# Separate weighted-row buffers and earlier row loads in the aggregation stage

A Trainium2 kernel in raw Bass, reviewed for correctness before it was run.

## The reference

~~~python
import numpy as np
import jax
import jax.numpy as jnp
def _softmax(x, axis=-1):
    return jax.nn.softmax(x, axis=axis)
def _gelu(x):
    return jax.nn.gelu(x, approximate=True)
def _silu(x):
    return jax.nn.silu(x)
def _sigmoid(x):
    return jax.nn.sigmoid(x)
def _layernorm(x, axis=-1, eps=1e-05):
    m = jnp.mean(x, axis=axis, keepdims=True)
    v = jnp.var(x, axis=axis, keepdims=True)
    return (x - m) / jnp.sqrt(v + eps)
def _scatter_add(tgt, idx, src, axis=0):
    return tgt.at[idx].add(src)
def _segment_sum(src, seg, n):
    return jax.ops.segment_sum(src, seg, n)
kernel_name = 'mk_gnn_resnorm_d1_gnn_r8_62e729'
def setup_inputs(seed: int=0):
    np.random.seed(seed)
    _w = jnp.asarray
    def _rec_inputs():
        import jax
        import jax.numpy as jnp
        _gk = jax.random.key(seed)
        x = 7.22e-05 + 1 * jax.random.normal(jax.random.fold_in(_gk, 1), (6250, 256), jnp.float32)
        src = jax.random.randint(jax.random.fold_in(_gk, 2), (200000,), 0, 6250, jnp.int32)
        dst = jnp.minimum((6250 * jax.random.uniform(jax.random.fold_in(_gk, 3), (200000,)) ** 2.0).astype(jnp.int32), 49999)
        _o = jnp.argsort(dst, stable=True)
        src = src[_o]
        dst = dst[_o]
        edge_attr_5 = jax.random.uniform(jax.random.fold_in(_gk, 11), (200000, 5), jnp.float32, 0.0, 99.9996)
        node_type_19 = jax.random.randint(jax.random.fold_in(_gk, 13), (6250,), 0, 19, jnp.int32)
        return (x, src, dst, edge_attr_5, node_type_19)
    x, src, dst, edge_attr_5, node_type_19 = _rec_inputs()
    def _L0_gnn_setup():
        import jax, jax.numpy as jnp
        import numpy as np
        N = 4096
        E = 16384
        IN = 256
        OUT = 256
        TD = 32
        H = 4
        T = 19
        PROJ = OUT - 2 * TD
        DK = (OUT - TD) // H
        SQRT_DK = float(np.sqrt(DK))
        LN_EPS = 1e-05
        def time_emb(t, w, b):
            return jnp.cos(jnp.log(t + 1.0)[:, None] * w[None, :] + b[None, :])
        def typed_linear(x, W, b, node_type):
            out = jnp.zeros((x.shape[0], W.shape[2]), x.dtype)
            for t in range(W.shape[0]):
                out = jnp.where((node_type == t)[:, None], x @ W[t] + b[t], out)
            return out
        def seg_softmax(att, idx, n):
            m = jax.ops.segment_max(att, idx, num_segments=n)
            e = jnp.exp(att - m[idx])
            s = jax.ops.segment_sum(e, idx, num_segments=n)
            return e / (s[idx] + 1e-16)
        key = jax.random.key(seed)
        ks = jax.random.split(key, 8)
        x = jax.random.normal(ks[0], (N, IN), jnp.float32)
        node_type = jax.random.randint(ks[1], (N,), 0, T, jnp.int32)
        edge_index = jax.random.randint(ks[2], (2, E), 0, N, jnp.int32)
        times = jax.random.uniform(ks[3], (E, 3), jnp.float32, 0.0, 100.0)
        edge_attr = jnp.concatenate([times, node_type[edge_index[0]][:, None].astype(jnp.float32), node_type[edge_index[1]][:, None].astype(jnp.float32)], axis=1)
        s = 0.02
        Wk = jax.random.normal(ks[4], (T, IN, PROJ), jnp.float32) * s
        Wq = jax.random.normal(ks[5], (T, IN, PROJ), jnp.float32) * s
        Wv = jax.random.normal(ks[6], (T, IN, PROJ), jnp.float32) * s
        bk = jnp.zeros((T, PROJ), jnp.float32)
        bq = jnp.zeros((T, PROJ), jnp.float32)
        bv = jnp.zeros((T, PROJ), jnp.float32)
        Wa = jax.random.normal(ks[7], (T, 2 * OUT, IN), jnp.float32) * s
        ba = jnp.zeros((T, IN), jnp.float32)
        gamma = jnp.ones((T, IN), jnp.float32)
        beta = jnp.zeros((T, IN), jnp.float32)
        w_time = jnp.asarray(1.0 / 10 ** np.linspace(0, 1.5, TD), jnp.float32)
        b_time = jnp.zeros((TD,), jnp.float32)
        return dict(x=x, node_type=node_type, edge_index=edge_index, edge_attr=edge_attr, Wk=Wk, bk=bk, Wq=Wq, bq=bq, Wv=Wv, bv=bv, Wa=Wa, ba=ba, gamma=gamma, beta=beta, w_time=w_time, b_time=b_time)
    _L0_gnn_all = _L0_gnn_setup()
    _L0_gnn_in = {k: v for k, v in _L0_gnn_all.items() if k in ('Wk', 'bk', 'Wq', 'bq', 'Wv', 'bv', 'Wa', 'ba', 'gamma', 'beta', 'w_time', 'b_time')}
    del _L0_gnn_all
    return {'x': x, 'src': src, 'dst': dst, 'edge_attr_5': edge_attr_5, 'node_type_19': node_type_19, 'L0_gnn_Wk': _L0_gnn_in['Wk'], 'L0_gnn_bk': _L0_gnn_in['bk'], 'L0_gnn_Wq': _L0_gnn_in['Wq'], 'L0_gnn_bq': _L0_gnn_in['bq'], 'L0_gnn_Wv': _L0_gnn_in['Wv'], 'L0_gnn_bv': _L0_gnn_in['bv'], 'L0_gnn_Wa': _L0_gnn_in['Wa'], 'L0_gnn_ba': _L0_gnn_in['ba'], 'L0_gnn_gamma': _L0_gnn_in['gamma'], 'L0_gnn_beta': _L0_gnn_in['beta'], 'L0_gnn_w_time': _L0_gnn_in['w_time'], 'L0_gnn_b_time': _L0_gnn_in['b_time']}
def reference(x, src, dst, edge_attr_5, node_type_19, L0_gnn_Wk, L0_gnn_bk, L0_gnn_Wq, L0_gnn_bq, L0_gnn_Wv, L0_gnn_bv, L0_gnn_Wa, L0_gnn_ba, L0_gnn_gamma, L0_gnn_beta, L0_gnn_w_time, L0_gnn_b_time):
    import jax
    import jax.numpy as jnp
    def _L0_gnn_ref(x, node_type, edge_index, edge_attr, Wk, bk, Wq, bq, Wv, bv, Wa, ba, gamma, beta, w_time, b_time):
        import jax, jax.numpy as jnp
        import numpy as np
        N = 4096
        E = 16384
        IN = 256
        OUT = 256
        TD = 32
        H = 4
        T = 19
        PROJ = OUT - 2 * TD
        DK = (OUT - TD) // H
        SQRT_DK = float(np.sqrt(DK))
        LN_EPS = 1e-05
        def time_emb(t, w, b):
            return jnp.cos(jnp.log(t + 1.0)[:, None] * w[None, :] + b[None, :])
        def typed_linear(x, W, b, node_type):
            out = jnp.zeros((x.shape[0], W.shape[2]), x.dtype)
            for t in range(W.shape[0]):
                out = jnp.where((node_type == t)[:, None], x @ W[t] + b[t], out)
            return out
        def seg_softmax(att, idx, n):
            m = jax.ops.segment_max(att, idx, num_segments=n)
            e = jnp.exp(att - m[idx])
            s = jax.ops.segment_sum(e, idx, num_segments=n)
            return e / (s[idx] + 1e-16)
        row, col = (edge_index[0], edge_index[1])
        n = x.shape[0]
        K = typed_linear(x, Wk, bk, node_type)
        Q = typed_linear(x, Wq, bq, node_type)
        V = typed_linear(x, Wv, bv, node_type)
        e0 = time_emb(edge_attr[:, 0], w_time, b_time)
        e1 = time_emb(edge_attr[:, 1], w_time, b_time)
        e2 = time_emb(edge_attr[:, 2], w_time, b_time)
        def edge_msgs(Kn, Qn, Vn, ek, eq):
            k = jnp.concatenate([Kn, ek], axis=1).reshape(-1, H, DK)
            q = jnp.concatenate([Qn, eq], axis=1).reshape(-1, H, DK)
            att = jnp.einsum('ehd,ed->eh', k, q.sum(axis=1)) / SQRT_DK
            v = jnp.concatenate([Vn, ek], axis=1).reshape(-1, H, DK)
            return (att, v)
        att, v = edge_msgs(K[row], Q[col], V[row], e1, e2)
        att_i, v_i = edge_msgs(K[col], Q[row], V[col], e2, e1)
        att = seg_softmax(att, col, n)
        att_i = seg_softmax(att_i, row, n)
        res = (v * att[:, :, None]).reshape(-1, H * DK)
        res = jnp.concatenate([res, e0], axis=1)
        res_i = (v_i * att_i[:, :, None]).reshape(-1, H * DK)
        res_i = jnp.concatenate([res_i, e0], axis=1)
        agg = jax.ops.segment_sum(res, col, num_segments=n) + jax.ops.segment_sum(res_i, row, num_segments=n)
        h = jnp.concatenate([agg, agg], axis=1)
        o = typed_linear(h, Wa, ba, node_type)
        y = o + x
        mu = y.mean(axis=-1, keepdims=True)
        var = y.var(axis=-1, keepdims=True)
        yn = (y - mu) / jnp.sqrt(var + LN_EPS)
        return yn * gamma[node_type] + beta[node_type]
    edge_index = jnp.stack([src, dst])
    x = _layernorm(x + _L0_gnn_ref(x, node_type_19, edge_index, edge_attr_5, L0_gnn_Wk, L0_gnn_bk, L0_gnn_Wq, L0_gnn_bq, L0_gnn_Wv, L0_gnn_bv, L0_gnn_Wa, L0_gnn_ba, L0_gnn_gamma, L0_gnn_beta, L0_gnn_w_time, L0_gnn_b_time), axis=-1)
    return x
_drawn_inputs = setup_inputs
def setup_inputs(seed=0):
    import zlib
    import numpy as np
    out = dict(_drawn_inputs(seed))
    spreads = {'L0_gnn_bk': (0.0, 0.8),
     'L0_gnn_bq': (0.0, 0.8),
     'L0_gnn_bv': (0.0, 0.8),
     'L0_gnn_ba': (0.0, 0.8),
     'L0_gnn_gamma': (1.0, 0.2),
     'L0_gnn_beta': (0.0, 0.1),
     'L0_gnn_b_time': (0.0, 0.1)}
    factors = {'L0_gnn_Wk': 8.0, 'L0_gnn_Wq': 8.0, 'L0_gnn_Wv': 8.0}
    for name, (base, spread) in spreads.items():
        noise = np.random.default_rng([zlib.crc32(name.encode()), seed]).standard_normal(out[name].shape)
        drawn = base * np.exp(spread * noise) if base else spread * noise
        out[name] = jnp.asarray(drawn.astype(out[name].dtype))
    for name, factor in factors.items():
        out[name] = (out[name] * factor).astype(out[name].dtype)
    return out
~~~

## The kernel before

This version passed the check below.

Parts that the change does not touch are left out, as marked.

~~~python
import math
from contextlib import ExitStack
import numpy as np
import concourse.bass as bass
from concourse import mybir
F32 = mybir.dt.float32
BF16 = mybir.dt.bfloat16
I32 = mybir.dt.int32
ALU = mybir.AluOpType
ACT = mybir.ActivationFunctionType
AX = mybir.AxisListType.X
P = 128
MAGIC = 12582912.0
LOW = -1.0e38
PAD_LO = 128.0
LN_EPS = 1e-05
class Sizes:
    def __init__(self, x, dst, Wk, Wa, w_time):
        self.N, self.IN = x.shape
        self.E = dst.shape[0]
        self.T, _, self.PROJ = Wk.shape
        self.TD = w_time.shape[0]
# ... lines 23 to 47 left out
def chain(eng, sem, base=0):
# ... lines 49 to 53 left out
    return link, n
def bc(ap, axis, count):
    shape = list(ap.shape)
    shape.insert(axis, count)
    return ap.unsqueeze(axis).broadcast_to(shape)
class Scope:
# ... lines 60 to 62 left out
    def sb(self, name, shape, dt=F32):
        return self.ctx.enter_context(self.nc.sbuf_tensor(f"{self.tag}_{name}", shape, dt))
    def pb(self, name, shape=(P, 512), dt=F32):
        return self.ctx.enter_context(self.nc.psum_tensor(f"{self.tag}_{name}", list(shape), dt))
    def sem(self, name):
        self.held.append(self.nc.alloc_semaphore(f"{self.tag}_{name}"))
# ... lines 69 to 97 left out
def group_nodes(nc, k, S, ntype, slots):
    T, NO, CN, NTT, N = S.T, S.NO, S.CN, S.NTT, S.N
    RN = N - CN * P
    per = 512 // NO
    parts = [(t, min(t + per, T)) for t in range(0, T, per)]
    with ExitStack() as ctx:
# ... lines 104 to 124 left out
        NIN = 16 * ((CN > 0) + (RN > 0))
# ... lines 126 to 160 left out
        def _(dve):
# ... lines 162 to 166 left out
            link(nc.vector.tensor_scalar(inval[:], ty[:], float(T), float(1 << 20), ALU.is_ge, ALU.mult))
            nc.vector.tensor_tensor(one[:], bc(ty[:], 1, T), bc(k.ramp[:, 0:T], 2, NO), ALU.is_equal).then_inc(s_one, 1)
            dve.wait_ge(s_sum, 1)
            for n, (a, b) in enumerate(parts):
# ... lines 171 to 212 left out
def project(nc, k, S, x, Wk, bk, Wq, bq, Wv, bv, table, qtable):
    H, DK, PROJ, T, KC, B, NBT, N, IN = S.H, S.DK, S.PROJ, S.T, S.KC, S.B, S.NBT, S.N, S.IN
    TAIL = PROJ - (H - 1) * DK
    WN = 2 * PROJ + DK
    with ExitStack() as ctx:
        s = Scope(nc, ctx, "proj")
        W = s.sb("W", [P, KC, T, WN])
# ... lines 220 to 234 left out
        def _(sp):
            for c in range(KC):
                r = slice(c * P, (c + 1) * P)
                sp.dma_start(Wqr[:, c, :, :], Wq[:, r, :].rearrange("t p n -> p t n")).then_inc(s_w, 16)
                sp.dma_start(W[:, c, :, 0:PROJ], Wv[:, r, :].rearrange("t p n -> p t n")).then_inc(s_w, 16)
                sp.dma_start(W[:, c, :, PROJ:2 * PROJ], Wk[:, r, :].rearrange("t p n -> p t n")).then_inc(s_w, 16)
            sp.dma_start(bias[:, :, 0:PROJ], bv.unsqueeze(0)).then_inc(s_w, 16)
            sp.dma_start(bias[:, :, PROJ:2 * PROJ], bk.unsqueeze(0)).then_inc(s_w, 16)
            sp.dma_start(bqr[:], bq.unsqueeze(0)).then_inc(s_w, 16)
            for h in range(2):
                sp.wait_ge(s_sc[h], 32 * B * (NBT // 2))
            if S.NO > 1:
                sp.dma_start(k.qs[:, 0:(S.NO - 1) * DK].rearrange("p (o f) -> p o f", f=DK),
                             qtable[0:(S.NO - 1) * P, :].rearrange("(o p) f -> p o f", p=P)).then_inc(s_q, 16)
            sp.dma_start(k.qs[0:S.LAST, (S.NO - 1) * DK:S.NO * DK], qtable[(S.NO - 1) * P:N, :]).then_inc(s_q, 16)
            sp.wait_ge(s_q, 32 if S.NO > 1 else 16)
        @block.gpsimd
# ... lines 252 to 273 left out
        def _(dve):
            link, _ = chain(dve, s_dve)
            dve.wait_ge(s_w, 16 * (3 * KC + 3))
            for to, of in ((W, Wqr), (bias, bqr)):
                lead = [slice(None)] * (len(of.shape) - 1)
# ... lines 279 to 284 left out
                link(nc.vector.tensor_tensor(o(0, TAIL), o(0, TAIL), q(3 * DK, PROJ), ALU.add))
            nc.vector.memset(k.qs[:, (S.NO - 1) * DK:S.NO * DK], 0.0).then_inc(s_wq, 1)
        @block.tensor
        def _(pe):
            pe.wait_ge(s_wq, 1)
            def body(n, h, turn, more):
# ... lines 291 to 299 left out
                for j in range(B):
# ... lines 301 to 306 left out
                    nc.tensor.matmul(pP[j][:, 0:WN], k.ones[0:1, :], bias[:].rearrange("p t n -> p (t n)")[:, bass.ds(types[j] * WN, WN)],
                                     start=False, stop=True).then_inc(s_p, 1)
            in_turns(pe, NBT, body)
        @block.scalar
        def _(act):
            def stage(n, h, turn):
                act.wait_ge(s_sc[h], 32 * B * turn)
                nc.scalar.activation(idx[h][:], k.nodes[:, bass.ds(n * B, B)], ACT.Copy).then_inc(s_idx, 1)
            def body(n, h, turn, more):
                if more:
                    stage(n + 1, 1 - h, turn + h)
                for j in range(2):
                    act.wait_ge(s_xT, 2 * n + j + 1)
                    act.wait_ge(s_p, n * B)
                    nc.scalar.activation(xT[:, 2 * j:2 * j + 2, :], pT[j][:], ACT.Copy).then_inc(s_xTc, 1)
                act.wait_ge(s_sc[h], 32 * B * turn)
                for j in range(B):
                    act.wait_ge(s_p, n * B + j + 1)
                    last = nc.scalar.activation(kv[h][:, j, :], pP[j][:, 0:WN], ACT.Copy)
                last.then_inc(s_kv, 1)
# ... lines 327 to 333 left out
def sort_edges(nc, k, S, src, dst, edge_attr, recs):
    CT, CE, REST, SG, NO, NT, REC = S.CT, S.CE, S.REST, S.SG, S.NO, S.NT, S.REC
    NG = CT // SG
# ... lines 337 to 351 left out
def count_owners(nc, k, S, src, dst, edge_attr, recs, raw, own, piece, ea, inval, ramp_hi, oh_lo, oh_hi, tri, sel, base):
    CT, CE, REST, SG, NO, NT, REC = S.CT, S.CE, S.REST, S.SG, S.NO, S.NT, S.REC
    NG = CT // SG
    TC = -(-NT // 4)
    assert TC <= 512
    with ExitStack() as ctx:
# ... lines 358 to 405 left out
        def _(dve):
# ... lines 407 to 420 left out
            with dve.Fori(0, NG // 2) as i:
                for par in range(2):
                    dve.wait_ge(s_h, 2 * i + par)
                    one_hots(nc, S, k, oh_lo, oh_hi, piece, ramp_hi, par, (2 * i + par) * SG).then_inc(s_oh, 1)
            dve.wait_ge(s_h, NG + 1)
            nc.vector.tensor_copy(hs[:, 0, :], pH[0][:, 0:NO])
# ... lines 427 to 447 left out
        def _(pe):
# ... lines 449 to 451 left out
            with pe.Fori(0, NG // 2) as i:
                for par in range(2):
                    pe.wait_ge(s_oh, 2 * i + par + 1)
                    for d in range(2):
                        for t in range(SG):
# ... lines 457 to 468 left out
def place_edges(nc, k, S, recs, raw, own, piece, ea, inval, ramp_hi, oh_lo, oh_hi, tri, sel, base):
    CT, SG, NO, NT, REC = S.CT, S.SG, S.NO, S.NT, S.REC
    NG, Q = CT // SG, S.SG // 4
    with ExitStack() as ctx:
# ... lines 473 to 499 left out
        def _(act):
            act.wait_ge(s_addr, 1)
            for d in range(2):
                act.wait_ge(s_cnt[d], 1)
                nc.scalar.activation(cur[:, d, :], pC[d][:, 0:NO], ACT.Copy).then_inc(s_cur[d], 1)
            with act.Fori(0, NG // 2) as i:
                for par in range(2):
# ... lines 507 to 510 left out
                    nc.scalar.activation(own_g[:, par], own[:, :, bass.ds(g * SG, SG)], ACT.Copy)
                    nc.scalar.activation(piece_g[:, par, 0:4 * SG].rearrange("p (d a t) -> p d a t", d=2, a=2), piece[:, :, :, bass.ds(g * SG, SG)], ACT.Copy).then_inc(s_stage, 1)
                    for d in range(2):
                        e = ea[:, bass.ds(g * SG, SG), :]
# ... lines 515 to 521 left out
                    act.wait_ge(s_rowp, g + 1)
                    nc.scalar.activation(rows[:], pT[0:64, 0, :], ACT.Copy).then_inc(s_rows, 1)
                    for q in range(Q):
                        n = Q * g + q
                        act.wait_ge(s_tps, n + 1)
                        nc.scalar.activation(t_lo[:], pT[:], ACT.Copy).then_inc(s_tlo, 1)
                        for t in range(4):
                            for d in range(2):
                                act.wait_ge(s_cnt[d], 4 * n + t + 2)
                                nc.scalar.activation(cur[:, d, :], pC[d][:, 0:NO], ACT.Copy).then_inc(s_cur[d], 1)
        @block.tensor
        def _(pe):
            for d in range(2):
                nc.tensor.matmul(pC[d][:, 0:NO], k.ident[:], base[:, d, :], start=True, stop=True).then_inc(s_cnt[d], 1)
            with pe.Fori(0, NG // 2) as i:
                for par in range(2):
# ... lines 538 to 541 left out
                    pe.wait_ge(s_rows, g + 1)
                    pe.wait_ge(s_oh, g + 1)
                    for q in range(Q):
                        n = Q * g + q
# ... lines 546 to 566 left out
        def _(dve):
            nc.vector.memset(piece_g[:], 0.0).then_inc(s_addr, 1)
            nc.vector.memset(slot[:], 0.0).then_inc(s_selr, 1)
            PER = 2 * 5
            with dve.Fori(0, NG // 2) as i:
                link, n_link = chain(dve, s_link, i * PER)
                for par in range(2):
                    g = 2 * i + par
                    dve.wait_ge(s_l, Q * g)
                    one_hots(nc, S, k, oh_lo, oh_hi, piece, ramp_hi, par, g * SG).then_inc(s_oh, 1)
                    dve.wait_ge(s_stage, 2 * g + 1)
                    for q in range(Q):
# ... lines 579 to 588 left out
                        nc.vector.tensor_tensor(prod[:, q % 2].rearrange("p (t d) o -> p t d o", d=2),
                                                pL[q % 2][:, 0:8 * NO].rearrange("p (t d o) -> p t d o", t=4, d=2),
                                                oh_hi[:, par, :, :, 4 * q:4 * q + 4].rearrange("p d o t -> p t d o"),
                                                ALU.mult).then_inc(s_selr, 1)
                        dve.wait_ge(s_selr, n + 2)
                        last = nc.vector.tensor_reduce(found[:, par, :, 4 * q:4 * q + 4].rearrange("p d t -> p t d"),
# ... lines 595 to 618 left out
def gather(nc, k, S, d, rec_d, table, spill, keys, att_d, w_time, b_time, other=None):
    NT, G, DK, PROJ, TD, H, REC, VW, ROW, NB = S.NT, S.G, S.DK, S.PROJ, S.TD, S.H, S.REC, S.VW, S.ROW, S.NB
    F3 = 3 * TD
    HF = G // 2 * F3
    QC = DK - TD
    with ExitStack() as ctx:
# ... lines 625 to 635 left out
        with ExitStack() as ctx2:
# ... lines 637 to 651 left out
            def _(act):
                for n, bs in enumerate(loads):
                    act.wait_ge(s_t, n + 1)
                    if n >= 2:
                        act.wait_ge(s_o, 16 * (n - 1))
                    nc.scalar.activation(attT[:, n % 2, 0:len(bs), :], pA[n % 2][:, 0:len(bs), :], ACT.Copy).then_inc(s_c, 1)
            @block.sync
            def _(sp):
# ... lines 660 to 666 left out
def prepare(nc, k, S, s, d, rec_d, keys, w_time, b_time, blk, wb, bq, att):
    NT, G, TD, REC, NB = S.NT, S.G, S.TD, S.REC, S.NB
    F3 = 3 * TD
    NK = NB * 32 // P + (NB * 32 % P > 0)
# ... lines 671 to 679 left out
    def _(sp):
        sp.dma_start(rec[:], rec_d.rearrange("(p c) f -> p c f", p=P)).then_inc(s_r, 16)
        sp.dma_start(wb[:, 0:TD], w_time.unsqueeze(0)).then_inc(s_w, 16)
        sp.dma_start(wb[:, TD:2 * TD], b_time.unsqueeze(0)).then_inc(s_w, 16)
        sp.wait_ge(s_blk, 1)
        for t in range(G):
            for word, col in ((0, 1), (1, 0), (2, 2)):
                sp.dma_start(blk[t * REC + word:t * REC + word + 1, t * F3 + col * TD:t * F3 + (col + 1) * TD], wb[:, 0:TD]).then_inc(s_w, 16)
            sp.dma_start(blk[t * REC + 3:t * REC + 4, t * F3:(t + 1) * F3], bq[:]).then_inc(s_w, 16)
        for n in range(NK):
            w = min(P, NB * 32 - n * P)
# ... lines 691 to 695 left out
        sp.wait_ge(s_ko, 16 * NK)
        sp.wait_ge(s_w, 32 + 64 * G)
    @block.vector
    def _(dve):
        link, _ = chain(dve, s_dve)
        link(nc.vector.memset(blk[:], 0.0))
        dve.wait_ge(s_w, 32)
        link(nc.vector.tensor_scalar(wb[:, 0:2 * TD], wb[:, 0:2 * TD], 1.0 / (2 * math.pi), None, ALU.mult))
        nc.vector.tensor_scalar(bq[:].rearrange("p (a b) -> p a b", a=3), bc(wb[:, TD:2 * TD], 1, 3), 0.25, None, ALU.add).then_inc(s_blk, 1)
        link(nc.vector.memset(key[:], -1.0))
        nc.vector.memset(att[:], 0.0)
        dve.wait_ge(s_r, 16)
        link(nc.vector.tensor_copy(key[:, 0:NT], rec[:, :, 3]))
        nc.vector.tensor_scalar(rec[:, :, 3], rec[:, :, 3], 0.0, 1.0, ALU.mult, ALU.add).then_inc(s_key, 1)
        link(nc.vector.tensor_copy(lo_i[:], key[:, 0:NT]))
        link(nc.vector.tensor_scalar(lo_i[:], lo_i[:], P - 1, None, ALU.bitwise_and))
# ... lines 712 to 722 left out
    def _(act):
# ... lines 724 to 726 left out
        for n in range(NK):
            w = min(P, NB * 32 - n * P)
            act.wait_ge(s_t, n + 1)
            nc.scalar.activation(keyT[0:w, n, :], pT[0:w, 0, :], ACT.Copy).then_inc(s_c, 1)
def scores(nc, k, S, s, d, rec_d, table, spill, blk, att, other):
    NT, G, DK, PROJ, TD, H, REC, VW, ROW = S.NT, S.G, S.DK, S.PROJ, S.TD, S.H, S.REC, S.VW, S.ROW
    F3 = 3 * TD
    HG = G // 2
    QC = DK - TD
    NI = NT // (2 * G)
# ... lines 737 to 749 left out
    XT = HG * F3
# ... lines 751 to 779 left out
    def _(pool):
        with pool.Fori(0, NI) as i:
            for h in range(2):
                pool.wait_ge(s_idx, 2 * i + h + 1)
                pool.wait_ge(s_att, 2 * i + h + 1)
                pool.wait_ge(s_v[h], 32 * i)
                pool.sem_inc(s_turn, 1)
                for t in range(G):
# ... lines 788 to 790 left out
    def _(sp):
        def records(n, h):
            sp.dma_start(rec[h][:], rec_v[:, bass.ds(n * G, G), :]).then_inc(s_rec[h], 16)
        def other_rows(n, h):
            sp.wait_ge(s_p, n * HG)
            sp.dma_start(o_row[h][:], other[:, bass.ds(n * G, G), :]).then_inc(s_orow[h], 16)
        def step(n, h, turn, ahead):
# ... lines 798 to 801 left out
            sp.wait_ge(s_g[h], 16 * G * (turn + 1))
            sp.dma_start(spill[:, bass.ds(n * G, G), 0:PROJ], row[h][:, :, 0:PROJ]).then_inc(s_v[h], 16)
            sp.wait_ge(s_sin, n + 1)
            sp.dma_start(spill[:, bass.ds(n * G, G), PROJ:VW], row[h][:, :, 2 * PROJ:ROW]).then_inc(s_v[h], 16)
            if ahead == 2 and other is not None:
                other_rows(n + 2, h)
# ... lines 808 to 813 left out
        for h in range(2):
            sp.wait_ge(s_v[h], 32 * NI)
    @block.scalar
    def _(act):
        def records(n, h, turn):
            act.wait_ge(s_g[h], 16 * G * turn)
            act.wait_ge(s_rec[h], 16 * (turn + 1))
            nc.scalar.activation(idx[h][:], rec[h][:].bitcast(I32)[:, :, 4], ACT.Copy).then_inc(s_idx, 1)
            act.wait_ge(s_lt, n)
            nc.scalar.activation(logs[h][:, 0:G * REC], rec[h][:].rearrange("p t f -> p (t f)"), ACT.Copy).then_inc(s_lg, 1)
        def transposed(n, h):
            act.wait_ge(s_lt, n + 1)
            nc.scalar.activation(logT[h][:], pX[0:G * REC, XT:XT + P], ACT.Copy).then_inc(s_ltc, 1)
            act.wait_ge(s_ot, n + 1)
            act.wait_ge(s_q, n)
            nc.scalar.activation(ohT[h][:], pO[:], ACT.Copy).then_inc(s_otc, 1)
        def whole_turns(n):
            for u in range(2):
                act.wait_ge(s_u[u], n + 1)
                act.wait_ge(s_fr[u], n)
                nc.scalar.activation(turns[:, u], pU[u], ACT.Copy, bias=MAGIC).then_inc(s_tu[u], 1)
        def other_one_hots(n, h):
            nc.scalar.activation(o_neg[h][:], k.lo[1 - d][:, bass.ds(n * G, G)], ACT.Copy, scale=-1.0).then_inc(s_neg, 1)
            act.wait_ge(s_neg, n + 1)
            for t in range(G):
                last = nc.scalar.activation(o_off[:, t, :], k.ramp[:], ACT.Abs, bias=o_neg[h][:, t:t + 1])
            last.then_inc(s_off, 1)
            act.wait_ge(s_off, n + 1)
            act.wait_ge(s_p, n * HG)
            nc.scalar.activation(o_oh[h][:], o_off[:], ACT.Relu, bias=1.0, scale=-1.0).then_inc(s_ooh, 1)
            act.wait_ge(s_ooh, n + 1)
        def step(n, h, turn, ahead):
            act.wait_ge(s_fr[1], n + 1)
            act.wait_ge(s_v[h], 32 * turn)
            act.wait_ge(s_att, n + 1)
            nc.scalar.activation(row[h][:, :, 2 * PROJ:ROW], frac[h][:, :, 0:2 * TD], ACT.Sin, scale=-2 * math.pi)
# ... lines 850 to 867 left out
    def _(pe):
        def transposes(n, h):
            pe.wait_ge(s_lg, n + 1)
            pe.wait_ge(s_fr[0], n)
            nc.tensor.transpose(pX[:, XT:XT + P], logs[h][:], k.ident[:]).then_inc(s_lt, 1)
            pe.wait_ge(s_oh, n + 1)
            pe.wait_ge(s_otc, n)
            for t in range(G):
# ... lines 876 to 883 left out
        def add_up(n, h, q):
            pe.wait_ge(s_add, n * HG + 2 * q + 2)
            for j in (2 * q, 2 * q + 1):
                for t in (2 * j, 2 * j + 1):
                    last = nc.tensor.matmul(pS[q][:, j % 2, :], o_oh[h][:, t, :], o_row[h][:, t, :],
                                            start=(t % 2 == 0), stop=(t % 2 == 1))
                last.then_inc(s_p, 1)
        def step(n, h, turn, ahead):
            _, tiles = nc.values_load_multi_w_load_instructions(
# ... lines 893 to 901 left out
            if other is not None:
                pe.wait_ge(s_ooh, n + 1)
                pe.wait_ge(s_w, n + 1)
                add_up(n, h, 0)
            if ahead:
# ... lines 907 to 909 left out
        if other is not None:
            nc.tensor.matmul(pS[0][:, 0, :], k.ident[:], k.acc[:, 0:VW], start=True, stop=True).then_inc(s_p, HG)
        transposes(0, 0)
        angles(0, 0)
        steps(pe, step)
    @block.vector
    def _(dve):
        nc.vector.memset(logs[0][:], 0.0).then_inc(s_att, 1)
        nc.vector.memset(logs[1][:], 0.0).then_inc(s_att, 1)
        if other is not None:
            nc.vector.memset(mark[:], 0.0).then_inc(s_add, HG)
        def own_one_hots(n, h):
            dve.wait_ge(s_ot, n)
            nc.vector.tensor_tensor(oh[h][:], bc(k.lo[d][:, bass.ds(n * G, G)], 1, P), k.ramp16[:, :, 0:G], ALU.is_equal).then_inc(s_oh, 1)
        def parts_of_turns(n, h):
            dve.wait_ge(s_sin, n)
# ... lines 926 to 929 left out
        def weigh(n, h, turn):
            dve.wait_ge(s_orow[h], 16 * (turn + 1))
            r = o_row[h][:, :, 0:H * DK].rearrange("p t (h f) -> p t h f", h=H)
            nc.vector.tensor_tensor(r, r, bc(att[:, bass.ds(n * G, G), :], 3, DK), ALU.mult).then_inc(s_w, 1)
        def add(n, q, tiles):
            dve.wait_ge(s_p, (n + 1) * HG + 2 * q + 2)
            for j in (2 * q, 2 * q + 1):
                dve.wait_ge(s_add, (n + 1) * HG + j)
                o = k.acc[:, bass.ds(tiles[2 * j] * VW, VW)]
                nc.vector.tensor_tensor(o, o, pS[q][:, j % 2, :], ALU.add).then_inc(s_add, 1)
        def step(n, h, turn, ahead):
            link, _ = chain(dve, s_link, n * 2)
# ... lines 942 to 968 left out
def softmax(nc, k, S, d, att_d, keys, alpha_d):
    TP, SPn, H, NT2 = S.TP, S.SP, S.H, S.NT2
    C = TP * P
    SCALE = 1.0 / math.sqrt(S.DK)
    with ExitStack() as ctx:
# ... lines 974 to 992 left out
        NIN = 1 + 2 * (SPn > 1)
# ... lines 994 to 1033 left out
        def _(dve):
# ... lines 1035 to 1039 left out
            link(nc.vector.tensor_tensor(run[:], key[:, 1:C + 2], key[:, 0:C + 1], ALU.is_equal))
            link(nc.vector.tensor_scalar(low[:], run[:, 0:C], -LOW, LOW, ALU.mult, ALU.add))
            link(nc.vector.tensor_scalar(stop[:], run[:, 1:C + 1], -1.0, 1.0, ALU.mult, ALU.add))
            for f, src in enumerate((low[:, 0:C], run[:, 0:C], run[:, 1:C + 1])):
                link(nc.vector.tensor_reduce(cin[:, f:f + 1], src, op=ALU.min, axis=AX))
# ... lines 1045 to 1064 left out
            def last_of_run(n):
                for h in range(H):
                    last = nc.vector.tensor_tensor(m[:, h, :], m[:, h, :], stop[:], ALU.mult)
                link(last)
                scans(n, True, run[:, 1:C + 1], m, v, 2, 0.0, ALU.mult, ALU.add)
            scans(0, False, low[:], a, m, 0, LOW, ALU.add, ALU.max)
            last_of_run(1)
            for h in range(H):
                nc.vector.tensor_tensor(a[:, h, :], a[:, h, :], v[:, h, :], ALU.subtract).then_inc(s_sub, 1)
            dve.wait_ge(s_exp, H)
            scans(2, False, run[:, 0:C], a, m, 1, 0.0, ALU.mult, ALU.add)
            last_of_run(3)
            for h in range(H):
                link(nc.vector.tensor_scalar(v[:, h, :], v[:, h, :], 1e-16, None, ALU.add))
                link(nc.vector.reciprocal(v[:, h, :], v[:, h, :]))
                nc.vector.tensor_tensor(a[:, h, :], a[:, h, :], v[:, h, :], ALU.mult).then_inc(s_o, 1)
def weights(nc, k, S, d, alpha_d, al):
    NB, H = S.NB, S.H
    with ExitStack() as ctx2:
        s2 = Scope(nc, ctx2, f"al{d}")
        alT = s2.sb("alT", [P, NB, P])
        s_i, s_t, s_c, s_z = s2.sem("i"), s2.sem("t"), s2.sem("c"), s2.sem("z")
        pA = [s2.pb(f"pA{n}", [P, 4, P]) for n in range(2)]
        block = ctx2.enter_context(nc.Block())
        loads = [list(range(b, min(b + 4, NB))) for b in range(0, NB, 4)]
        @block.sync
        def _(sp):
            sp.dma_start(alT[:], alpha_d.rearrange("(b t) h e -> (t h) b e", t=32)).then_inc(s_i, 16)
        @block.tensor
        def _(pe):
            pe.wait_ge(s_i, 16)
            for n, bs in enumerate(loads):
                if n >= 2:
                    pe.wait_ge(s_c, n - 1)
                for j, b in enumerate(bs):
                    last = nc.tensor.transpose(pA[n % 2][:, j, :], alT[:, b, :], k.ident[:])
                last.then_inc(s_t, 1)
        @block.scalar
        def _(act):
            for n, bs in enumerate(loads):
                act.wait_ge(s_t, n + 1)
                nc.scalar.activation(al[:, bs[0] * 32:(bs[-1] + 1) * 32, :].rearrange("p t h -> p (t h)"),
                                     pA[n % 2][:, 0:len(bs), :].rearrange("p b e -> p (b e)"), ACT.Copy).then_inc(s_c, 1)
        @block.vector
        def _(dve):
            if d == 0:
                nc.vector.memset(k.acc[:], 0.0)
def aggregate(nc, k, S, d, spill, alpha_d):
    NT, G, DK, H, VW, NT2 = S.NT, S.G, S.DK, S.H, S.VW, S.NT2
    NI = NT // (2 * G)
    with ExitStack() as ctx:
        al = Scope(nc, ctx, f"agg{d}").sb("al", [P, NT2, H])
        weights(nc, k, S, d, alpha_d, al)
        with ExitStack() as ctx2:
            s2 = Scope(nc, ctx2, f"sum{d}")
            row = [s2.sb(f"row{n}", [P, G, VW]) for n in range(2)]
            oh = [s2.sb(f"oh{n}", [P, G, P]) for n in range(2)]
            off = [s2.sb(f"off{n}", [P, G, P]) for n in range(2)]
            neg = [s2.sb(f"neg{n}", [P, G]) for n in range(2)]
            mark = s2.sb("mark", [P, 1])
            pS = [s2.pb(f"pS{n}") for n in range(8)]
            s_v = [s2.sem(f"v{n}") for n in range(2)]
            s_w, s_p, s_add, s_oh, s_neg, s_off = [s2.sem(n) for n in ("w", "p", "add", "oh", "neg", "off")]
            block = ctx2.enter_context(nc.Block())
            @block.sync
            def _(sp):
                with sp.Fori(0, NI) as i:
                    for h in range(2):
                        sp.wait_ge(s_p, (2 * i + h) * (G // 2))
                        sp.dma_start(row[h][:], spill[:, bass.ds((2 * i + h) * G, G), :]).then_inc(s_v[h], 16)
            @block.tensor
            def _(pe):
                nc.tensor.matmul(pS[0][:, 0:VW], k.ident[:], k.acc[:, 0:VW], start=True, stop=True).then_inc(s_p, G // 2)
                with pe.Fori(0, NI) as i:
                    for h in range(2):
                        n = 2 * i + h
                        pe.wait_ge(s_oh, n + 1)
                        pe.wait_ge(s_w, n + 1)
                        for t in range(G):
                            if t % 2 == 0:
                                pe.wait_ge(s_add, (n + 1) * (G // 2) + t // 2 - G // 2 + 1)
                            last = nc.tensor.matmul(pS[h * (G // 2) + t // 2][:, 0:VW], oh[h][:, t, :], row[h][:, t, :],
                                                    start=(t % 2 == 0), stop=(t % 2 == 1))
                            if t % 2:
                                last.then_inc(s_p, 1)
            @block.scalar
            def _(act):
                with act.Fori(0, NI) as i:
                    for h in range(2):
                        n = 2 * i + h
                        nc.scalar.activation(neg[h][:], k.lo[d][:, bass.ds(n * G, G)], ACT.Copy, scale=-1.0).then_inc(s_neg, 1)
                        act.wait_ge(s_neg, n + 1)
                        for t in range(G):
                            last = nc.scalar.activation(off[h][:, t, :], k.ramp[:], ACT.Abs, bias=neg[h][:, t:t + 1])
                        last.then_inc(s_off, 1)
                        act.wait_ge(s_off, n + 1)
                        act.wait_ge(s_p, n * (G // 2))
                        nc.scalar.activation(oh[h][:], off[h][:], ACT.Relu, bias=1.0, scale=-1.0).then_inc(s_oh, 1)
            @block.vector
            def _(dve):
                nc.vector.memset(mark[:], 0.0).then_inc(s_add, G)
                def weigh(n, h, turn):
                    dve.wait_ge(s_v[h], 16 * (turn + 1))
                    r = row[h][:, :, 0:H * DK].rearrange("p t (h f) -> p t h f", h=H)
                    nc.vector.tensor_tensor(r, r, bc(al[:, bass.ds(n * G, G), :], 3, DK), ALU.mult).then_inc(s_w, 1)
                def add(n, h):
                    _, tiles = nc.values_load_multi_w_load_instructions(
                        k.otile[d][0:1, bass.ds(n * G, G)], engines=[nc.vector.engine], min_val=0, max_val=S.NO - 1,
                        skip_runtime_bounds_check_because="an owner's tile")
                    for j in range(G // 2):
                        dve.wait_ge(s_p, (n + 1) * (G // 2) + j + 1)
                        dve.wait_ge(s_add, n * (G // 2) + G + j)
                        o = k.acc[:, bass.ds(tiles[2 * j] * VW, VW)]
                        nc.vector.tensor_tensor(o, o, pS[h * (G // 2) + j][:, 0:VW], ALU.add).then_inc(s_add, 1)
                weigh(0, 0, 0)
                if NI > 1:
                    with dve.Fori(0, NI - 1) as i:
                        weigh(2 * i + 1, 1, i)
                        add(2 * i, 0)
                        weigh(2 * i + 2, 0, i + 1)
                        add(2 * i + 1, 1)
                weigh(2 * NI - 1, 1, NI - 1)
                add(2 * NI - 2, 0)
                add(2 * NI - 1, 1)
def store_sums(nc, k, S, sums):
    OUT, NO, N = S.OUT, S.NO, S.N
    with ExitStack() as ctx:
        s = Scope(nc, ctx, "sums")
        s_o = s.sem("o")
        block = ctx.enter_context(nc.Block())
        @block.sync
        def _(sp):
            if NO > 1:
                sp.dma_start(sums[0:(NO - 1) * P, :].rearrange("(o p) f -> p o f", p=P),
                             k.acc[:, 0:(NO - 1) * OUT].rearrange("p (o f) -> p o f", f=OUT)).then_inc(s_o, 16)
            sp.dma_start(sums[(NO - 1) * P:N, :], k.acc[0:S.LAST, (NO - 1) * OUT:NO * OUT]).then_inc(s_o, 16)
            sp.wait_ge(s_o, 32 if NO > 1 else 16)
def output(nc, k, S, x, sums, Wa, ba, gamma, beta, out):
    T, OUT, IN, B, NBT, N = S.T, S.OUT, S.IN, S.B, S.NBT, S.N
    OC = OUT // P
    with ExitStack() as ctx:
        s = Scope(nc, ctx, "out")
        W = s.sb("W", [P, OC, T, IN])
        W2 = s.sb("W2", [P, T, IN])
        bias = s.sb("bias", [1, T, 3 * IN])
        idx = [s.sb(f"idx{h}", [P, B], I32) for h in range(2)]
        xr = [s.sb(f"xr{h}", [P, B, IN]) for h in range(2)]
        ag = [s.sb(f"ag{h}", [P, B, OUT]) for h in range(2)]
        z = [s.sb(f"z{h}", [P, B, IN]) for h in range(2)]
        aT = s.sb("aT", [P, B, OUT])
# ... lines 1215 to 1219 left out
        pG = [s.pb(f"pG{n}", [P, 2, IN]) for n in range(B)]
        s_w, s_w2, s_wr, s_clr, s_idx, s_aT, s_aTc, s_p, s_y, s_gb, s_z, s_link, s_mean, s_sq, s_var, s_root, s_turn = [
            s.sem(n) for n in ("w", "w2", "wr", "clr", "idx", "aT", "aTc", "p", "y", "gb", "z", "link", "mean", "sq", "var", "root", "turn")]
        s_g = [s.sem(f"g{h}") for h in range(2)]
# ... lines 1224 to 1226 left out
        def _(sp):
            for c in range(OC):
                sp.dma_start(W[:, c], Wa[:, c * P:(c + 1) * P, :].rearrange("t p n -> p t n")).then_inc(s_w, 16)
            for j, b in enumerate((ba, gamma, beta)):
                sp.dma_start(bias[:, :, j * IN:(j + 1) * IN], b.unsqueeze(0)).then_inc(s_w, 16)
            for c in range(OC):
                if c:
# ... lines 1234 to 1261 left out
        def _(pe):
            pe.wait_ge(s_wr, OC)
            def body(n, h, turn, more):
# ... lines 1265 to 1274 left out
                for j in range(B):
# ... lines 1276 to 1281 left out
                    nc.tensor.matmul(pP[j // 2][:, j % 2, :], k.ones[0:1, :], flat[:, bass.ds(types[j] * (3 * IN), IN)],
                                     start=False, stop=True).then_inc(s_p, 1)
                pe.wait_ge(s_gb, n)
                for j in range(B):
                    nc.tensor.matmul(pG[j][:].rearrange("p a n -> p (a n)"), k.ones[0:1, :],
                                     flat[:, bass.ds(types[j] * (3 * IN) + IN, 2 * IN)], start=True, stop=True).then_inc(s_p, 1)
            in_turns(pe, NBT, body)
        @block.scalar
        def _(act):
            def stage(n, h, turn):
                act.wait_ge(s_sc[h], 16 * B * turn)
                nc.scalar.activation(idx[h][:], k.nodes[:, bass.ds(n * B, B)], ACT.Copy).then_inc(s_idx, 1)
            def body(n, h, turn, more):
                if more:
                    stage(n + 1, 1 - h, turn + h)
                for j in range(2):
                    act.wait_ge(s_aT, 2 * n + j + 1)
                    act.wait_ge(s_p, n * 2 * B)
                    nc.scalar.activation(aT[:, 2 * j:2 * j + 2, :], pT[j][:], ACT.Copy).then_inc(s_aTc, 1)
                for r in range(2):
                    act.wait_ge(s_mean, 2 * n + r + 1)
# ... lines 1303 to 1311 left out
        def _(dve):
            dve.wait_ge(s_w, 16 * (OC + 3))
            for c in range(OC):
                dve.wait_ge(s_w2, 16 * (c + 1))
                nc.vector.tensor_tensor(W[:, c], W[:, c], W2[:], ALU.add).then_inc(s_wr, 1)
            PER = 7
            def body(n, h, turn, more):
                link, n_link = chain(dve, s_link, n * PER)
                def normalise(to, r, sem):
                    link(nc.vector.tensor_reduce(st[:, 0, :], y[:], op=ALU.add, axis=AX))
                    nc.vector.tensor_scalar(st[:, 1, :], st[:, 0, :], -1.0 / IN, None, ALU.mult).then_inc(s_mean, 1)
                    dve.wait_ge(s_sq, 2 * n + r + 1)
                    nc.vector.tensor_scalar(st[:, 3, :], st[:, 2, :], 1.0 / IN, LN_EPS, ALU.mult, ALU.add).then_inc(s_var, 1)
                    dve.wait_ge(s_root, 2 * n + r + 1)
                    link(nc.vector.reciprocal(st[:, 5, :], st[:, 4, :]))
                    for j in range(B):
                        last = nc.vector.tensor_scalar(to[:, j, :], y[:, j, :], st[:, 1, j:j + 1], st[:, 5, j:j + 1], ALU.add, ALU.mult)
                    if sem is None:
                        link(last)
                    else:
                        last.then_inc(sem, 1)
                for j in range(2):
                    dve.wait_ge(s_p, n * 2 * B + 2 * j + 2)
                    last = nc.vector.tensor_tensor(y[:, 2 * j:2 * j + 2, :], xr[h][:, 2 * j:2 * j + 2, :], pP[j][:], ALU.add)
                last.then_inc(s_y, 1)
                dve.wait_ge(s_y, n + 1)
                normalise(y, 0, None)
                dve.wait_ge(s_p, (n + 1) * 2 * B)
                for j in range(B):
                    last = nc.vector.tensor_tensor(y[:, j, :], y[:, j, :], pG[j][:, 0, :], ALU.mult)
                link(last)
                for j in range(B):
# ... lines 1344 to 1354 left out
def gnn_resnorm(nc, x, src, dst, edge_attr_5, node_type_19, Wk, bk, Wq, bq, Wv, bv, Wa, ba, gamma, beta, w_time, b_time, out):
    Scope.held = []
    S = Sizes(x, dst, Wk, Wa, w_time)
    recs = [nc.dram_tensor(f"recs{d}", [P * S.NT, S.REC], F32, kind="Internal").ap() for d in range(2)]
    slots = nc.dram_tensor("slots", [P * S.NTT, 1], I32, kind="Internal").ap()
    qtable = nc.dram_tensor("qtable", [S.N, S.DK], F32, kind="Internal").ap()
    sums = nc.dram_tensor("sums", [S.N, S.OUT], F32, kind="Internal").ap()
    table = nc.dram_tensor("table", [S.N, 2 * S.PROJ], F32, kind="Internal").ap()
    spill = [nc.dram_tensor(f"spill{d}", [P, S.NT, S.VW], F32, kind="Internal").ap() for d in range(2)]
    keys = [nc.dram_tensor(f"keys{d}", [S.NT2, P], F32, kind="Internal").ap() for d in range(2)]
    att = [nc.dram_tensor(f"att{d}", [S.NT2, S.H, P], F32, kind="Internal").ap() for d in range(2)]
    alpha = [nc.dram_tensor(f"alpha{d}", [S.NT2, S.H, P], F32, kind="Internal").ap() for d in range(2)]
# ... lines 1367 to 1400 left out
_INS = ["x", "src", "dst", "edge_attr_5", "node_type_19", "L0_gnn_Wk", "L0_gnn_bk", "L0_gnn_Wq", "L0_gnn_bq", "L0_gnn_Wv",
        "L0_gnn_bv", "L0_gnn_Wa", "L0_gnn_ba", "L0_gnn_gamma", "L0_gnn_beta", "L0_gnn_w_time", "L0_gnn_b_time"]
def kernel(**inputs):
# ... lines 1404 to 1407 left out
    for name in _INS:
        a = np.ascontiguousarray(inputs[name])
        arrays[f"in_{name}"] = a
        args.append(nc.dram_tensor(f"in_{name}", a.shape, mybir.dt.from_np(a.dtype), kind="ExternalInput").ap())
    out = nc.dram_tensor("out_x", inputs["x"].shape, F32, kind="ExternalOutput").ap()
# ... lines 1413 to 1416 left out
~~~

## The change

The aggregation stage used to weigh each loaded group of spilled rows in place, so a row buffer could be refilled only after its matmuls had finished. The new version multiplies out of place into a second pair of buffers, `wrow`, and the Scalar engine copies the unweighted time-embedding columns across. The matmuls read only `wrow`, so the Sync engine can refill `row[h]` as soon as the multiply and the copy have read it. The first two loads are issued before the loop, which lets loads run ahead of the matmuls.

~~~diff
--- before.py
+++ after.py
@@ -1117,34 +1117,40 @@
         weights(nc, k, S, d, alpha_d, al)
         with ExitStack() as ctx2:
             s2 = Scope(nc, ctx2, f"sum{d}")
             row = [s2.sb(f"row{n}", [P, G, VW]) for n in range(2)]
+            wrow = [s2.sb(f"wrow{n}", [P, G, VW]) for n in range(2)]
             oh = [s2.sb(f"oh{n}", [P, G, P]) for n in range(2)]
             off = [s2.sb(f"off{n}", [P, G, P]) for n in range(2)]
             neg = [s2.sb(f"neg{n}", [P, G]) for n in range(2)]
             mark = s2.sb("mark", [P, 1])
             pS = [s2.pb(f"pS{n}") for n in range(8)]
             s_v = [s2.sem(f"v{n}") for n in range(2)]
-            s_w, s_p, s_add, s_oh, s_neg, s_off = [s2.sem(n) for n in ("w", "p", "add", "oh", "neg", "off")]
+            s_w, s_e0, s_p, s_add, s_oh, s_neg, s_off = [s2.sem(n) for n in ("w", "e0", "p", "add", "oh", "neg", "off")]
             block = ctx2.enter_context(nc.Block())
             @block.sync
             def _(sp):
-                with sp.Fori(0, NI) as i:
-                    for h in range(2):
-                        sp.wait_ge(s_p, (2 * i + h) * (G // 2))
-                        sp.dma_start(row[h][:], spill[:, bass.ds((2 * i + h) * G, G), :]).then_inc(s_v[h], 16)
+                for h in range(2):
+                    sp.dma_start(row[h][:], spill[:, h * G:(h + 1) * G, :]).then_inc(s_v[h], 16)
+                if NI > 1:
+                    with sp.Fori(0, NI - 1) as i:
+                        for h in range(2):
+                            sp.wait_ge(s_w, 2 * i + h + 1)
+                            sp.wait_ge(s_e0, 2 * i + h + 1)
+                            sp.dma_start(row[h][:], spill[:, bass.ds((2 * i + h + 2) * G, G), :]).then_inc(s_v[h], 16)
             @block.tensor
             def _(pe):
                 nc.tensor.matmul(pS[0][:, 0:VW], k.ident[:], k.acc[:, 0:VW], start=True, stop=True).then_inc(s_p, G // 2)
                 with pe.Fori(0, NI) as i:
                     for h in range(2):
                         n = 2 * i + h
                         pe.wait_ge(s_oh, n + 1)
                         pe.wait_ge(s_w, n + 1)
+                        pe.wait_ge(s_e0, n + 1)
                         for t in range(G):
                             if t % 2 == 0:
                                 pe.wait_ge(s_add, (n + 1) * (G // 2) + t // 2 - G // 2 + 1)
-                            last = nc.tensor.matmul(pS[h * (G // 2) + t // 2][:, 0:VW], oh[h][:, t, :], row[h][:, t, :],
+                            last = nc.tensor.matmul(pS[h * (G // 2) + t // 2][:, 0:VW], oh[h][:, t, :], wrow[h][:, t, :],
                                                     start=(t % 2 == 0), stop=(t % 2 == 1))
                             if t % 2:
                                 last.then_inc(s_p, 1)
             @block.scalar
@@ -1159,15 +1165,18 @@
                         last.then_inc(s_off, 1)
                         act.wait_ge(s_off, n + 1)
                         act.wait_ge(s_p, n * (G // 2))
                         nc.scalar.activation(oh[h][:], off[h][:], ACT.Relu, bias=1.0, scale=-1.0).then_inc(s_oh, 1)
+                        act.wait_ge(s_v[h], 16 * (i + 1))
+                        nc.scalar.activation(wrow[h][:, :, H * DK:VW], row[h][:, :, H * DK:VW], ACT.Copy).then_inc(s_e0, 1)
             @block.vector
             def _(dve):
                 nc.vector.memset(mark[:], 0.0).then_inc(s_add, G)
                 def weigh(n, h, turn):
                     dve.wait_ge(s_v[h], 16 * (turn + 1))
-                    r = row[h][:, :, 0:H * DK].rearrange("p t (h f) -> p t h f", h=H)
-                    nc.vector.tensor_tensor(r, r, bc(al[:, bass.ds(n * G, G), :], 3, DK), ALU.mult).then_inc(s_w, 1)
+                    dve.wait_ge(s_p, n * (G // 2))
+                    r, w = [a[h][:, :, 0:H * DK].rearrange("p t (h f) -> p t h f", h=H) for a in (row, wrow)]
+                    nc.vector.tensor_tensor(w, r, bc(al[:, bass.ds(n * G, G), :], 3, DK), ALU.mult).then_inc(s_w, 1)
                 def add(n, h):
                     _, tiles = nc.values_load_multi_w_load_instructions(
                         k.otile[d][0:1, bass.ds(n * G, G)], engines=[nc.vector.engine], min_val=0, max_val=S.NO - 1,
                         skip_runtime_bounds_check_because="an owner's tile")
~~~

## The check

The check is the build for the chip, then a run in the instruction-level simulator with its race detector on. The run must end, and the outputs must be finite and agree with the reference within bounds. The ways it can end:

A. it passes
B. a data race: two accesses to the same memory (SBUF, PSUM or DRAM) that nothing orders, a PSUM bank conflict among them
C. a semaphore race: a wait that different increments can meet, or an increment or clear that is not ordered with a wait and can change what the wait sees
D. deadlock or hang: instructions wait on each other for ever, whether the build finds the cycle, the simulator stops, or the run times out
E. NaN or inf turns up in an output or on the way
F. wrong values: finite, but they differ from the reference by more than the check allows
G. a read of memory that was never written or still holds another tile's data, or an access out of bounds
H. the build refuses the kernel: no space, an operand or instruction that the hardware rules do not allow, or a check of the builder such as low-precision accumulation
I. the chip stops the program with an error

## The review, before the run

The indices `h * (G // 2) + t // 2` address eight PSUM banks, so G = 8 and each step n = 2i + h adds 4 to `s_p`. The opening identity matmul adds another 4. After PE step m, `s_p` is therefore 4 + 4(m+1).

**`wrow[h]`, reuse.** Step n overwrites what PE step n-2 read, and that step ends at `s_p` = 4n.
- The Vector engine now has `dve.wait_ge(s_p, n * (G // 2))`, which is exactly 4n.
- The Scalar engine's write has no wait of its own on `s_p`. `act.wait_ge(s_p, n * (G // 2))` stands just before the `oh` activation in the same stream, so it covers the copy too.
- For n = 0 and n = 1 there is no earlier reader.

**`wrow[h]`, production.** The Vector engine writes columns 0:H*DK = 0:224, and the Scalar engine writes H*DK:VW = 224:256. Spill holds PROJ + 2·TD = 192 + 64 = 256 columns, so the two pieces tile the row with no gap and no overlap. PE waits for both `s_w` and `s_e0` at n + 1, so it cannot read unwritten bytes. `scores` already has different agents working on disjoint column ranges of one row buffer.

**`row[h]`, refill.** The load for step n+2 waits for `s_w` and `s_e0` at n + 1. Those are its only two readers, the multiply and the copy of step n. PE no longer reads `row`, so dropping the old `s_p` wait is sound. Both readers waited for the previous load, so consecutive loads into one buffer are ordered as well.

**`s_v[h]`.** Each load adds 16, and turn i is awaited as 16(i+1) by both readers. The next load on that semaphore is issued only after both have passed, so partial DMA increments from two loads cannot mix.

**Load counts.** There are two static loads plus 2(NI-1) in the loop, 2·NI in all. The last loop slice starts at (2(NI-2)+1+2)·G = (2·NI-1)·G and ends at NT. No load is skipped or out of bounds.

**Deadlock.**
- Vector order is weigh0, weigh1, add0, weigh2, add1, and so on. weigh(n+1) waits for PE step n-1.
- PE step n-1 needs `s_add` up to 4n. That is reached after add(n-3), which stands earlier in the Vector stream.
- add(n-1), also earlier than weigh(n+1), already waits for all of PE step n-1. The new wait is met on arrival in the steady state.
- The Scalar copy of step n needs load n. That load needs multiply and copy n-2, so every dependence points backwards.
- weigh(0) waits for zero. `transposes(0, 0)` already uses such waits.

**PSUM.** Step n writes a bank after `s_add` ≥ 4n + j + 1, which is the value after add(n-2) has drained it. This is unchanged.

**Start of the block.** `row[1]` now loads at once, where before it waited for the opening matmul. Its bytes may have belonged to `alT` in `weights`, in an earlier block. `row[0]` was already loaded with no effective wait under the same boundary, so the boundary that protected it protects `row[1]`.

**Space.** `wrow` adds 2 × 8 × 256 × 4 = 16 KiB per partition. `al` is roughly 25 KiB, the four row buffers are 32 KiB, and `oh` with `off` is 16 KiB. That is well below what `scores` holds beside the same `k.acc`. One more semaphore is allocated. The total cannot be counted from the excerpt, but crossing the limit by exactly this one is unlikely.

**Shapes and numerics.** All operands are fp32, the 4-D view is the same for `row` and `wrow`, and `al` is broadcast as before. An fp32 Copy activation preserves the e0 columns, so the values do not change.

The least trusted place is the Scalar copy, which relies on a wait placed for another instruction. In-order issue on that engine closes it. The semaphore total is the only doubt the shown code leaves open.

A 93%, B 2%, C 1%, D 1%, E 0.3%, F 0.7%, G 0.5%, H 1.3%, I 0.2%

Forecast: A

## The result

The version passed the check.

## Which parts matter

Each of these was run through the same check:

- the change without its part at lines 1131 to 1134 (from `with sp.Fori(0, NI) as i:`) of the kernel before: passed the check
- the change without its part at lines 1163 to 1169 (from `@block.vector`) of the kernel before: deadlocked ("DeadlockException: Deadlock detected! / simulate(): machine quiescent with 6 timeline(s) still parked — deadlock: /   core 0 I-6297: parked on SemWait { wait: SyncWait { sync_type: semaphore, id: 108, ant_name: Some("sum1_p"), wait_mode: sem_ge_reg, wait_value: None, wait_reg: Some("Activation_tmp_6294") }, receive_overhead_ns: 8 }")

## Why

The full change passed. Two runs with a part left out show which pieces depend on each other.

**Refilling `row[h]`.** The load for step n+2 waits for `s_w` and `s_e0` at n + 1. Those are raised by the multiply and the copy of step n, now the only readers of `row`. PE reads `wrow` instead, so the load need not wait for PE.

The run with the old Sync loop also passed. There, load n waits for `s_p` at 4n (G = 8, which the eight-bank index implies). The opening matmul adds 4, so 4n means that PE step n-2 has finished. PE itself waited for `s_w` and `s_e0` at n-1, so the same two reads are ordered through PE. The out-of-place scheme therefore passes the check with either load schedule.

Dropping only `sp.wait_ge(s_e0, 2 * i + h + 1)` would let a load overwrite columns that the copy has not read (not run).

**Producing `wrow[h]`.** The multiply writes 0:H*DK and the copy writes H*DK:VW. PE waits for both semaphores.

The second run shows how tightly `s_e0` binds the engines. The left-out part starts at `@block.vector`. In the diff, the two added Scalar lines stand directly before that line, in the same block of changes as the Vector lines. A deadlock fits only if those two lines went too, because the line ending `.then_inc(s_e0, 1)` is the sole producer of `s_e0`.

The streams then run as follows:
- PE issues its opening matmul, so `s_p` is 4. At step 0 it parks on `pe.wait_ge(s_e0, n + 1)`.
- Sync issues its two static loads. In its loop it passes `s_w` and parks on `s_e0`.
- Vector runs weigh 0 and weigh 1, then parks in add 0, which needs `s_p` at 5.
- Scalar passes `act.wait_ge(s_p, n * (G // 2))` at n = 0 and n = 1, which need 0 and 4. At n = 2 it needs 8 and parks.

Scalar's is the wait that the message prints, on `sum1_p`. Scalar waits for PE, and PE waits for an increment that no instruction makes. It is a missing producer, not a cycle. The hang also hides that `wrow` then has no writer at all.

**Reusing `wrow[h]`.** Step n overwrites what PE step n-2 read, which is finished at `s_p` = 4n. The Scalar copy stands after `act.wait_ge(s_p, n * (G // 2))`, placed for `oh`. Moving the copy above that wait would leave it unordered against PE (not run).

For the multiply, add n-2 stands before weigh n in the Vector stream, and its last wait on `s_p` is already for 4n. The new `dve.wait_ge(s_p, n * (G // 2))` thus repeats an existing order for n ≥ 2. It adds no cycle, and at n = 1 the opening matmul meets it. Whether the check passes without it was not run.

**Load counts.** Two static loads and 2(NI - 1) in the loop make 2·NI. The last slice starts at (2·NI - 1)·G. Each reader waits for 16 per turn on that buffer's own `s_v[h]`.

**What the runs do not settle.** They do not show the space left after the 16 KiB of `wrow`, only that the build accepted it. The message speaks of six parked timelines and prints one. No run removes a single wait, so which waits are strictly needed rests on counting.

## On a chip

The pass says nothing of whether the earlier loads save time, and no run on a chip is shown. The two loads that may be in flight together use separate semaphores, `s_v[0]` and `s_v[1]`, and each is awaited at full multiples of 16; the Trainium skill's page "DMA: Bandwidth & Descriptors" asks for one semaphore per in-flight slot, because with two DMAs in flight on one semaphore the later one's increments can fill the count before the earlier one has fully landed. That the waits on these loads also hold on silicon rests on that page and the code.

## The review in hindsight

The forecast was right. The step that decided it was listing the readers of `row` again after PE had been moved to `wrow`: "Those are its only two readers, the multiply and the copy of step n." The pass of the full change agrees with this. The run with the old Sync loop does not test it, since there every refill waits for PE as well.

The review also found that the Scalar copy depends on a wait placed for `oh`, and that add n-1 before weigh n+1 makes the new Vector wait already met on arrival.

Its deadlock paragraph argued from the order of the dependences, "every dependence points backwards". It did not say that PE and Sync both hang on one producer of `s_e0`, which is the failure that the second run shows. That does not affect the verdict, because the line is present in the changed version.

## What to carry to other kernels

When an in-place update becomes out of place, list the readers and writers of both buffers again. Check that the refill waits for every reader and any writer that remains on the old buffer, that the consumer waits for every writer of a piece, and that each writer of the new buffer waits for the consumer of that buffer's previous turn. When a change adds a semaphore, find the instruction that raises it and every engine that waits on it: with the producer left out here, the printed wait was on another semaphore, two steps downstream of the missing increment.
